# A change to a kernel

A Trainium2 kernel in Tile for eight cores. Each change is traced through the code before it is run; then its result is given, and at the end why.

## The inputs

From the reference program:

~~~python
kernel_name = 'mk_seq_preln_d1_jaxref_r8_d914cf'
_drawn_inputs = setup_float32
def setup_float32(seed: int=0):
    np.random.seed(seed)
    _w = jnp.asarray
    def _L0_attn_setup():
        import jax, jax.numpy as jnp
        import numpy as np
        N_HEADS = 16
        HEAD_DIM = 64
        DIM = 128
        BATCH = 2
        SEQ = 256
        key = jax.random.key(0)
        ks = jax.random.split(key, 6)
        hd = N_HEADS * HEAD_DIM
        scale_in = 1.0 / np.sqrt(DIM)
        scale_out = 1.0 / np.sqrt(hd)
        return {'x': jax.random.normal(ks[0], (BATCH, SEQ, DIM), dtype=jnp.float32), 'Wq': jax.random.normal(ks[1], (DIM, hd), dtype=jnp.float32) * scale_in, 'Wk': jax.random.normal(ks[2], (DIM, hd), dtype=jnp.float32) * scale_in, 'Wv': jax.random.normal(ks[3], (DIM, hd), dtype=jnp.float32) * scale_in, 'Wo': jax.random.normal(ks[4], (hd, DIM), dtype=jnp.float32) * scale_out, 'bo': jnp.zeros((DIM,), dtype=jnp.float32)}
    _L0_attn_in = _L0_attn_setup()
    def _L0_ffn_setup():
        import jax, jax.numpy as jnp
        import numpy as np
        NUM_EXPERTS = 160
        TOP_K = 8
        ROUTED_SCALE = 2.5
        HIDDEN = 128
        INTER = 64
        key = jax.random.key(0)
        ks = jax.random.split(key, 7)
        B, S = (1, 256)
        return {'hidden_states': jax.random.normal(ks[0], (B, S, HIDDEN), dtype=jnp.float32), 'router_w': jax.random.normal(ks[1], (NUM_EXPERTS, HIDDEN), dtype=jnp.float32) * 0.02, 'expert_bias': jnp.zeros((NUM_EXPERTS,), dtype=jnp.float32), 'w_gate': jax.random.normal(ks[2], (NUM_EXPERTS, INTER, HIDDEN), dtype=jnp.float32) * 0.02, 'w_down': jax.random.normal(ks[3], (NUM_EXPERTS, HIDDEN, INTER), dtype=jnp.float32) * 0.02, 'w_gate_shared': jax.random.normal(ks[4], (INTER, HIDDEN), dtype=jnp.float32) * 0.02, 'w_down_shared': jax.random.normal(ks[5], (HIDDEN, INTER), dtype=jnp.float32) * 0.02}
    _L0_ffn_in = _L0_ffn_setup()
    _d = {'L0_attn_x': _L0_attn_in['x'], 'L0_attn_Wq': _L0_attn_in['Wq'], 'L0_attn_Wk': _L0_attn_in['Wk'], 'L0_attn_Wv': _L0_attn_in['Wv'], 'L0_attn_Wo': _L0_attn_in['Wo'], 'L0_attn_bo': _L0_attn_in['bo'], 'L0_ffn_router_w': _L0_ffn_in['router_w'], 'L0_ffn_expert_bias': _L0_ffn_in['expert_bias'], 'L0_ffn_w_gate': _L0_ffn_in['w_gate'], 'L0_ffn_w_down': _L0_ffn_in['w_down'], 'L0_ffn_w_gate_shared': _L0_ffn_in['w_gate_shared'], 'L0_ffn_w_down_shared': _L0_ffn_in['w_down_shared']}
    _x0 = _d['L0_attn_x']
    _d['L0_attn_x'] = jax.random.normal(jax.random.fold_in(jax.random.key(0), 1), (16, 256, 128), dtype=_x0.dtype)
    del _x0
    return _d
def setup_float32(seed=0):
    import zlib
    import numpy as np
    out = dict(_drawn_inputs(seed))
    spreads = {'L0_attn_bo': (0.0, 0.1), 'L0_ffn_expert_bias': (0.0, 0.578)}
    factors = {'L0_ffn_router_w': 3.685,
     'L0_ffn_w_gate': 3.522,
     'L0_ffn_w_down': 3.508,
     'L0_ffn_w_gate_shared': 3.117,
     'L0_ffn_w_down_shared': 3.07}
    for name, (base, spread) in spreads.items():
        noise = np.random.default_rng([zlib.crc32(name.encode()), seed]).standard_normal(out[name].shape)
        drawn = base * np.exp(spread * noise) if base else spread * noise
        out[name] = jnp.asarray(drawn.astype(out[name].dtype))
    for name, factor in factors.items():
        out[name] = (out[name] * factor).astype(out[name].dtype)
    return out
def setup_inputs():
    return {k: jnp.asarray(v).astype(jnp.bfloat16) for k, v in setup_float32(0).items()}
~~~

## The kernel

This version passes the check below.

~~~python
import re
import concourse.bass as bass
from concourse import mybir
from concourse.masks import make_identity
BF = mybir.dt.bfloat16
F32 = mybir.dt.float32
ACTF = mybir.ActivationFunctionType
ALU = mybir.AluOpType
AX = mybir.AxisListType
ORDER = """
Ln1 xT0 xTc0 Lo1 k02 q01 k02e q02 q01e v10 q02e q03 v10e k01 q03e wg1 Lm1 k01e k00 A6 wg1e k00e A2 xT1 E6 q00 xTc1 wg0 q00e v01 E2 k03 wg0e
A1 v11 v01e k03e wd1 E1 k11 v11e v00 A3 k11e v00e A0 B6 E3 wd1e v20 Na6 k12 Nb6 q11 v20e k12e A4 E0 wd0 q11e B3 B2 E4 wd0e sw Na3 A7 swc B0
Na2 E7 Nb3 A5 Nb2 q13 Na0 E5 k10 Nb0 B1 q13e B4 A13 k10e Na1 Na4 A9 Nb1 E13 v30 Nb4 k13 v30e v31 k13e T0 v31e E9 B5 q10 T0e A15 q10e B7 Na5
v21 E15 Na7 O0 Nb5 Nb7 A11 v21e X0 A12 La0 E11 q12 B15 q12e T1 E12 A8 Na15 Lb0 B9 Nb15 E8 R0 T1e A10 B11 Na9 Rc0 E10 B12 Nb9 L0 A14 Na11
Na12 Lg0 B13 Nb11 E14 B10 Ka0 G0 Na10 Nb12 Th0 O1 Pb0 Nb10 U0 B14 Kb0 B8 Na13 Na14 G1 X1 Nb14 C0 Na8 Nb13 Nb8 S10 T3 C0e U1 G2 La1 T2 U2 T3e
G3 O3 Ss0 Lb1 U3 R1 G4 Rc1 T2e S11 L1 G5 U4 X3 M0 O2 U5 S20 Lg1 G6 M1 D0 Ss1 U6 M2 G7 X2 D1 M3 U7 G8 La2 D2 Th1 Pb1 Ka1 gt0 G9 U8 Kb1 D3 M4
U9 C1 G10 C1e Lb2 D4 M5 U10 R2 G11 Rc2 Sx0 S12 M6 L2 G12 U11 S21 M7 D5 U12 G13 Lg2 M8 D6 Th2 La3 U13 G14 Ka2 D7 U14 M9 G15 D8 Lb3 U15 gs0 R3
G16 Sx1 gt1 D9 M10 U16 G17 Rc3 M11 D10 Pb2 U17 M12 G18 D11 Kb2 U18 F0 L3 M13 G19 C2 Lg3 G20 U19 C2e M14 D12 U20 D13 M15 G21 FLa Th3 Pb3 S13
D14 U21 Ka3 G22 Kb3 D15 U22 M16 C3 G23 M17 Ss3 D16 U23 G24 M18 D17 U24 M19 G25 M20 D18 U25 G26 M21 D19 U26 G27 M22 D20 U27 C3e D21 M23 FLb
G28 M24 D22 U28 G29 M25 D23 U29 G30 M26 D24 U30 gs1 G31 FLc D25 gt2 M27 U31 D26 M28 G32 gt3 Ss2 gs3 G33 U32 D27 gs2 D28 U33 M29 G34 M30 D29
U34 F1 G35 M31 D30 U35 M32 D31 G36 M33 G37 U36 M34 D32 D33 U37 M35 G38 M36 D34 U38 G39 M37 D35 U39 D36 M38 S22 S23 D37 M39 D38 Sx2 D39 Sx3
F2 F3
"""
ENG = dict(p.split(":") for p in """
q00e:D k00e:A q01e:D k01e:A q02e:A k02e:A q03e:A k03e:D v00e:D v01e:A v10e:D v11e:D q10e:A k10e:A q11e:D k11e:A q12e:D k12e:D q13e:D k13e:A
v20e:A v21e:A v30e:D v31e:D wg0e:D wd0e:D wg1e:D wd1e:D T0e:D C0e:D T1e:D C1e:D T2e:D C2e:D T3e:D C3e:D
""".split())
SHIFT = 40.0
MESH = ("core_a", "core_b", "hbm")
def input_shard_spec():
    return {
        "L0_attn_x": (MESH, None, None),
        "L0_ffn_w_gate": (MESH, None, None),
        "L0_ffn_w_down": (MESH, None, None),
    }
def kernel(tc, ins, outs):
    nc = tc.nc
    x_in = ins["L0_attn_x"]
    out = outs[0]
    NT, NB, H, D, E, NP = 4, 2, 16, 64, 160, 8
    groups = [list(range(8))]
    from contextlib import ExitStack
    ctx = ExitStack()
    with ctx:
        const = ctx.enter_context(tc.tile_pool(name="const", bufs=1))
        work = ctx.enter_context(tc.tile_pool(name="work", bufs=4))
        pexp = ctx.enter_context(tc.tile_pool(name="pexp", bufs=5))
        cbp = ctx.enter_context(tc.tile_pool(name="cbp", bufs=12))
        moe = ctx.enter_context(tc.tile_pool(name="moe", bufs=3))
        dram = ctx.enter_context(tc.tile_pool(name="dram", bufs=1, space=bass.MemoryType.DRAM))
        ps2 = ctx.enter_context(tc.tile_pool(name="ps2", bufs=2, space=bass.MemoryType.PSUM))
        ps1 = ctx.enter_context(tc.tile_pool(name="ps1", bufs=4, space=bass.MemoryType.PSUM))
        eps = const.tile([128, 1], F32, name="eps")
        sq = const.tile([128, 1], F32, name="sq")
        nc.vector.memset(eps[:], 1e-5)
        nc.scalar.activation(sq[:], eps[:], ACTF.Sqrt)
        x_sb = const.tile([128, NT, 128], BF, name="x_sb")
        nc.sync.dma_start(out=x_sb[:, 0:2, :].rearrange("p t d -> p (t d)"), in_=x_in[0, :, :].rearrange("(p t) d -> p (t d)", t=2))
        nc.scalar.dma_start(out=x_sb[:, 2:4, :], in_=x_in[1, :, :].rearrange("(t p) d -> p t d", t=2))
        wq = const.tile([128, 1024], BF, name="wq")
        wk = const.tile([128, 1024], BF, name="wk")
        wv = const.tile([128, 1024], BF, name="wv")
        nc.scalar.dma_start(out=wq[:], in_=ins["L0_attn_Wq"][:, :])
        nc.sync.dma_start(out=wk[:], in_=ins["L0_attn_Wk"][:, :])
        nc.scalar.dma_start(out=wv[:], in_=ins["L0_attn_Wv"][:, :])
        wg_n = const.tile([128, 10, 128], BF, name="wg_n")
        nc.sync.dma_start(out=wg_n[:], in_=ins["L0_ffn_w_gate"][:, :, :].rearrange("e i h -> (e i) h").rearrange("(p f) h -> p f h", f=10))
        wd_n = const.tile([128, 20, 64], BF, name="wd_n")
        nc.sync.dma_start(out=wd_n[:], in_=ins["L0_ffn_w_down"][:, :, :].rearrange("e h i -> h e i"))
        bo_b = const.tile([128, 128], BF, name="bo_b")
        nc.sync.dma_start(out=bo_b[:], in_=ins["L0_attn_bo"][:].partition_broadcast(128))
        rw_a = const.tile([128, 128], BF, name="rw_a")
        rw_b = const.tile([128, 128], BF, name="rw_b")
        nc.sync.dma_start(out=rw_a[:], in_=ins["L0_ffn_router_w"][0:128, :])
        nc.gpsimd.memset(rw_b[:], 0.0)
        nc.sync.dma_start(out=rw_b[0:32, :], in_=ins["L0_ffn_router_w"][128:160, :])
        wo = const.tile([128, 8, 128], BF, name="wo")
        nc.sync.dma_start(out=wo[:], in_=ins["L0_attn_Wo"][:, :].rearrange("(k p) d -> p k d", p=128))
        wgs = const.tile([128, 128], BF, name="wgs")
        wds = const.tile([128, 128], BF, name="wds")
        nc.gpsimd.memset(wgs[64:128, :], 0.0)
        nc.gpsimd.memset(wds[:, 64:128], 0.0)
        nc.sync.dma_start(out=wgs[0:64, :], in_=ins["L0_ffn_w_gate_shared"][:, :])
        nc.sync.dma_start(out=wds[:, 0:64], in_=ins["L0_ffn_w_down_shared"][:, :])
        eb_b = const.tile([128, E], BF, name="eb_b")
        nc.sync.dma_start(out=eb_b[:], in_=ins["L0_ffn_expert_bias"][:].partition_broadcast(128))
        ident = const.tile([128, 128], BF, name="ident")
        make_identity(nc, ident[:])
        mhalf = const.tile([128, NT], F32, name="mhalf")
        warm = const.tile([128, 512], BF, name="warm")
        va = [[const.tile([128, 8, 65], BF, name=f"va{t}{h}") for h in range(2)] for t in range(NT)]
        xn = const.tile([128, NT, 128], BF, name="xn")
        xnT = [const.tile([128, 256], BF, name=f"xnT{b}") for b in range(NB)]
        wmine = [const.tile([128, 10, 128], BF, name=f"wmine{h}") for h in range(2)]
        wallg = const.tile([128, 8, 1280], BF, name="wallg")
        walld = const.tile([128, 8, 1280], BF, name="walld")
        qT = [[const.tile([128, 2, 256], BF, name=f"qT{b}{h}") for h in range(4)] for b in range(NB)]
        kT = [[const.tile([128, 2, 256], BF, name=f"kT{b}{h}") for h in range(4)] for b in range(NB)]
        xb = [const.tile([128, 128], F32, name=f"xb{g}") for g in range(NT)]
        smallT = const.tile([128, 4, 128], BF, name="smallT")
        x1 = [const.tile([128, 128], F32, name=f"x1{g}") for g in range(NT)]
        gs = [const.tile([128, 1], F32, name=f"gs{g}") for g in range(NT)]
        x2T = [const.tile([128, 128], BF, name=f"x2T{g}") for g in range(NT)]
        rcs = const.tile([128, NT, H], F32, name="rcs")
        ob = [const.tile([128, 2, 128], BF, name=f"ob{b}") for b in range(NB)]
        oall = [const.tile([128, 8, 256], BF, name="oall0")] + [const.tile([64, 8, 2, 128], BF, name=f"oall{i}") for i in (1, 2)]
        cw0 = const.tile([128, 208], BF, name="cw0")
        nc.gpsimd.memset(cw0[:, 160:208], 0.0)
        cdr = [dram.tile([E, 128], BF, name=f"cdr{g}") for g in range(1, NT)]
        cbq = []
        ones = const.tile([128, 128], BF, name="ones")
        good = const.tile([128, 2], BF, name="good")
        goods = const.tile([128, 8, 2], BF, name="goods")
        flag = const.tile([1, 1], mybir.dt.int32, name="flag")
        DQ = [nc.sync]
        st = {}
        def ln_stats(src, n, root=False):
            stt = work.tile([128, n, 6], F32, name="ln_st", tag="ln_st")
            for i in range(n):
                nc.vector.bn_stats(out=stt[:, i, :], in_=src[:, i, :])
            return ln_rest(stt, n, root)
        def ln_rest(stt, n, root=False):
            mv = work.tile([128, n, 2], F32, name="ln_mv", tag="ln_mv")
            for i in range(n):
                nc.vector.bn_aggr(out=mv[:, i, :], in_=stt[:, i, :])
            if root:
                sd = work.tile([128, n], F32, name="ln_sd", tag="ln_sd")
                nc.scalar.activation(sd[:], mv[:, :, 1], ACTF.Sqrt, bias=eps[:])
                return mv, sd
            ve = work.tile([128, n], F32, name="ln_ve", tag="ln_ve")
            nc.vector.tensor_scalar_add(ve[:], mv[:, :, 1], 1e-5)
            rs = work.tile([128, n], F32, name="ln_rs", tag="ln_rs")
            nc.gpsimd.tensor_tensor(out=rs[:], in0=ve[:], in1=mhalf[:, 0:n], op=ALU.pow)
            return mv, rs
        def ln_apply(src, dst, n, mv, rs, eng=nc.vector):
            for i in range(n):
                eng.tensor_scalar(
                    out=dst[:, i, :],
                    in0=src[:, i, :],
                    scalar1=mv[:, i, 0:1],
                    scalar2=rs[:, i : i + 1],
                    op0=ALU.subtract,
                    op1=ALU.mult,
                )
        def evac(n, dst, src):
            if ENG[n] == "A":
                nc.scalar.copy(dst, src)
            else:
                nc.vector.tensor_copy(dst, src)
        def Ln(b):
            stt = st["ln1"] = work.tile([128, 2, 6], F32, name="ln_st", tag="ln_st")
            for i in range(2):
                nc.vector.bn_stats(out=stt[:, i, :], in_=x_sb[:, 2 + i, :])
        def Lo(b):
            st["ln1"] = ln_rest(st["ln1"], 2)
        def Lm(b):
            ln_apply(x_sb[:, 2:4, :], xn[:, 2:4, :], 2, *st.pop("ln1"))
        def xT(b):
            pt = st["xT", b] = ps1.tile([128, 256], BF, name="pt", tag="one")
            for i in range(2):
                nc.tensor.transpose(pt[:, i * 128 : (i + 1) * 128], xn[:, 2 * b + i, :], ident[:])
        def xTc(b):
            nc.vector.tensor_copy(xnT[b][:], st.pop(("xT", b))[:])
        def q(b, u, w=wq, key="q"):
            ps = st[key, b, u] = ps1.tile([128, 2, 256], F32, name="qk", tag="one")
            for j in range(2):
                p = 2 * u + j
                nc.tensor.matmul(ps[:, j, :], lhsT=w[:, p * 128 : (p + 1) * 128], rhs=xnT[b][:], start=True, stop=True)
        def k(b, u):
            q(b, u, wk, "k")
        def qe(b, u):
            evac(f"q{b}{u}e", qT[b][u][:], st.pop(("q", b, u))[:])
        def ke(b, u):
            evac(f"k{b}{u}e", kT[b][u][:], st.pop(("k", b, u))[:])
        def v(t, h):
            ps = st["v", t, h] = ps1.tile([128, 512], F32, name="vv", tag="one")
            tt = t % 2 * 128
            nc.tensor.matmul(ps[:], lhsT=xnT[t // 2][:, tt : tt + 128], rhs=wv[:, h * 512 : (h + 1) * 512], start=True, stop=True)
        def ve(t, h):
            evac(f"v{t}{h}e", va[t][h][:, :, 0:64], st.pop(("v", t, h))[:].rearrange("p (h d) -> p h d", d=64))
        def wg(h):
            pw = st["wg", h] = ps1.tile([128, 5, 128], BF, name="pw", tag="one")
            for i in range(5):
                nc.tensor.transpose(pw[:, i, :], wg_n[:, 5 * h + i, :], ident[:])
        def wd(h):
            pw = st["wd", h] = ps1.tile([128, 5, 128], BF, name="pw", tag="one")
            for i in range(5):
                t = 5 * h + i
                nc.tensor.transpose(pw[:, i, :], wd_n[:, 2 * t : 2 * t + 2, :].rearrange("p a i -> p (a i)"), ident[:])
        def wge(h):
            view = wmine[0][:].rearrange("p k f -> p (k f)").rearrange("p (q f) -> p f q", f=10)
            evac(f"wg{h}e", view[:, 5 * h : 5 * h + 5, :], st.pop(("wg", h))[:])
            gather("g")
        def wde(h):
            evac(f"wd{h}e", wmine[1][:, 5 * h : 5 * h + 5, :], st.pop(("wd", h))[:])
            gather("d")
        def gather(which):
            st["n", which] = st.get(("n", which), 0) + 1
            for i, (w, dst) in enumerate((("g", wallg), ("d", walld))):
                if st.get(("n", w)) == 2 and (w == "g" or st.get(("n", "g")) == 3):
                    st["n", w] = 3
                    with tc.collective(replica_groups=groups, shared_outs=[dst[:]], sems=1) as cc:
                        (recv,) = cc.sems
                        inc = cc.remote_dma_broadcast_einops(
                            dst[:], wmine[i][:].rearrange("p k f -> p (k f)"), remote_sem=recv, repeat="R p f -> S p R f"
                        )
                        cc.wait_inc(recv, inc, acquire=[dst[:]])
        def sw():
            pr = st["sw"] = ps1.tile([128, 4, 128], BF, name="pr", tag="one")
            for i, w in enumerate((rw_a, rw_b, wgs, wds)):
                nc.tensor.transpose(pr[:, i, :], w[:], ident[:])
        def swc():
            pr = st.pop("sw")
            nc.vector.tensor_copy(smallT[:], pr[:])
        def A(n):
            g, u = divmod(n, 4)
            b, it = divmod(g, 2)
            ps = st["A", n] = ps2.tile([128, 2, 512], F32, name="s_ji", tag="two")
            for pp in range(2):
                for jt in range(2):
                    for o in range(2):
                        r = slice(64 * o, 64 * o + 64)
                        c0 = (2 * pp + jt) * 128
                        nc.tensor.matmul(
                            ps[:, o, c0 : c0 + 128],
                            lhsT=kT[b][u][r, pp, jt * 128 : jt * 128 + 128],
                            rhs=qT[b][u][r, pp, it * 128 : it * 128 + 128],
                            start=True,
                            stop=True,
                        )
        def E_(n):
            e = st["E", n] = pexp.tile([128, 2, 512], BF, name="pT", tag="pT")
            nc.scalar.activation(e[:], st.pop(("A", n))[:], ACTF.Exp, scale=0.125, bias=-SHIFT)
        def B(n):
            g, u = divmod(n, 4)
            b, it = divmod(g, 2)
            e = st.pop(("E", n))
            po = st["B", n] = ps1.tile([128, 4, 65], F32, name="po", tag="one")
            for c in range(4):
                pp, o = divmod(c, 2)
                h = 4 * u + c
                for jt in range(2):
                    c0 = (2 * pp + jt) * 128
                    nc.tensor.matmul(
                        po[:, c, :],
                        lhsT=e[:, o, c0 : c0 + 128],
                        rhs=va[2 * b + jt][h // 8][:, h % 8, :],
                        start=(jt == 0),
                        stop=(jt == 1),
                    )
        def Na(n):
            g, u = divmod(n, 4)
            nc.vector.reciprocal(rcs[:, g, 4 * u : 4 * u + 4].unsqueeze(2), st["B", n][:, :, 64:65])
        def Nb(n):
            g, u = divmod(n, 4)
            if ("at", g) not in st:
                st["at", g] = work.tile([128, 1024], BF, name="a_sb", tag="a_sb", bufs=4)
            nc.vector.tensor_tensor(
                out=st["at", g][:, u * 256 : (u + 1) * 256].rearrange("p (c d) -> p c d", d=64),
                in0=st.pop(("B", n))[:, :, 0:64],
                in1=rcs[:, g, 4 * u : 4 * u + 4].unsqueeze(2).to_broadcast([128, 4, 64]),
                op=ALU.mult,
            )
        def T(g):
            pa = st["T", g] = ps1.tile([128, 8, 128], BF, name="pa", tag="one")
            at = st.pop(("at", g))
            for i in range(8):
                nc.tensor.transpose(pa[:, i, :], at[:, i * 128 : (i + 1) * 128], ident[:])
        def Te(g):
            if "xb" not in st:
                st["xb"] = True
                for i in range(NT):
                    nc.gpsimd.tensor_tensor(out=xb[i][:], in0=x_sb[:, i, :], in1=bo_b[:], op=ALU.add)
            st["aT", g] = work.tile([128, 8, 128], BF, name="aT", tag="aT")
            evac(f"T{g}e", st["aT", g][:], st.pop(("T", g))[:])
        def O(g):
            aT = st.pop(("aT", g))
            pw_ = st["O", g] = ps1.tile([128, 128], F32, name="pwo", tag="one")
            for i in range(8):
                nc.tensor.matmul(pw_[:], lhsT=aT[:, i, :], rhs=wo[:, i, :], start=(i == 0), stop=(i == 7))
        def X(g):
            nc.vector.tensor_tensor(out=x1[g][:], in0=st.pop(("O", g))[:], in1=xb[g][:], op=ALU.add)
        def La(g):
            st["ln", g] = ln_stats(x1[g][:].unsqueeze(1), 1)
        def Lb(g):
            x2 = st["x2", g] = work.tile([128, 1, 128], BF, name="x2", tag="x2")
            ln_apply(x1[g][:].unsqueeze(1), x2, 1, *st.pop(("ln", g)))
        def R(g):
            pt = st["R", g] = ps1.tile([128, 128], BF, name="pt2", tag="one")
            nc.tensor.transpose(pt[:], st.pop(("x2", g))[:, 0, :], ident[:])
        def Rc(g):
            nc.vector.tensor_copy(x2T[g][:], st.pop(("R", g))[:])
        def L(g):
            pl = st["L", g] = ps1.tile([128, E], F32, name="pl", tag="one")
            nc.tensor.matmul(pl[:], lhsT=x2T[g][:], rhs=smallT[:].rearrange("p a f -> p (a f)")[:, 0:E], start=True, stop=True)
        def Lg(g):
            lg = st["lg", g] = work.tile([128, E], F32, name="lg", tag="lg")
            nc.vector.tensor_tensor(out=lg[:], in0=st.pop(("L", g))[:], in1=eb_b[:], op=ALU.add)
        def Th(g):
            th = st["th", g] = work.tile([128, E], F32, name="th", tag="th")
            nc.scalar.activation(th[:], st["lg", g][:], ACTF.Tanh, scale=0.5)
        def Pb(g):
            pb = st["pb", g] = work.tile([128, E], F32, name="pb", tag="pb")
            nc.scalar.activation(pb[:], st.pop(("th", g))[:], ACTF.Copy, scale=0.5, bias=0.5)
        def Ka(g):
            lg = st["lg", g]
            t8 = st["t8", g] = work.tile([128, 8], F32, name="t8", tag="t8")
            nc.vector.max(out=t8[:], in_=lg[:])
            rep = st["rep", g] = work.tile([128, E], F32, name="rep", tag="rep")
            nc.vector.match_replace(out=rep[:], in_to_replace=t8[:], in_values=lg[:], imm_value=-3.0e38)
        def Kb(g):
            rep, pb = st.pop(("rep", g)), st.pop(("pb", g))
            cw = st["cw", g] = cw0 if g == 0 else work.tile([128, E], BF, name="cw", tag="cw")
            if g == 0:
                view = cw[:, 0:160].rearrange("p (k q a) -> p a q k", a=2, q=10)
            else:
                view = cw[:].rearrange("p (q a k) -> p a q k", a=2, q=10)
            for a in range(2):
                nc.vector.scalar_tensor_tensor(
                    out=view[:, a, :, :],
                    in0=rep[:].rearrange("p (q k a) -> p q k a", k=8, a=2)[:, :, :, a],
                    scalar=-2.9e38,
                    in1=pb[:].rearrange("p (q k a) -> p q k a", k=8, a=2)[:, :, :, a],
                    op0=ALU.is_lt,
                    op1=ALU.mult,
                )
        def gt(g):
            t = st["gt", g] = work.tile([128, 8], F32, name="gtt", tag="gtt")
            nc.scalar.activation(t[:], st["t8", g][:], ACTF.Tanh, scale=0.5)
        def gs_(g):
            t = st.pop(("gt", g))
            nc.vector.tensor_scalar(out=t[:], in0=t[:], scalar1=0.5, scalar2=0.5, op0=ALU.mult, op1=ALU.add)
            nc.vector.tensor_reduce(out=gs[g][:], in_=t[:], op=ALU.add, axis=AX.X)
            nc.vector.tensor_scalar(out=gs[g][:], in0=gs[g][:], scalar1=1e-9, scalar2=0.4, op0=ALU.add, op1=ALU.mult)
            nc.vector.reciprocal(gs[g][:], gs[g][:])
        def C(g):
            cw = st.pop(("cw", g))
            if g == 0:
                pc = st["C", g] = ps1.tile([68, 8, 128], BF, name="pc", tag="one")
                for i in range(8):
                    nc.tensor.transpose(pc[:, i, :], cw[:, 20 * i : 20 * i + 68], ident[:])
            else:
                pc = st["C", g] = ps1.tile([80, 2, 128], BF, name="pc", tag="one")
                for i in range(2):
                    nc.tensor.transpose(pc[:, i, :], cw[:, 80 * i : 80 * i + 80], ident[:])
        def Ce(g):
            pc = st.pop(("C", g))
            if g == 0:
                crow = work.tile([20, 8, 128], BF, name="crow", tag="crow", bufs=1)
                evac(f"C{g}e", crow[:], pc[0:20, :, :])
                st["crow", g] = crow[:].rearrange("(q a) k t -> q a (k t)", a=2)
            else:
                c80 = work.tile([80, 2, 128], BF, name="c80", tag="c80")
                evac(f"C{g}e", c80[:], pc[:])
                DQ[-1].dma_start(out=cdr[g - 1][:].rearrange("(h r) t -> r h t", h=2), in_=c80[:])
                st["crow", g] = cdr[g - 1][:].rearrange("(q a k) t -> q a (k t)", a=2, k=8)
            spread()
        def spread():
            while len(cbq) < 40 and ("crow", len(cbq) // 10) in st and len(cbq) - pos["m"] < 12:
                crow, qq = st["crow", len(cbq) // 10], len(cbq) % 10
                cbt = cbp.tile([128, 8, 128], BF, name="cbt", tag="cbt")
                src = crow[qq].unsqueeze(1).to_broadcast([2, 64, 1024])
                DQ[-1].dma_start(out=cbt[:].rearrange("p k t -> p (k t)"), in_=src)
                cbq.append(cbt)
        def S1(g):
            z = st["S1", g] = ps1.tile([128, 128], F32, name="zs", tag="one")
            nc.tensor.matmul(z[:], lhsT=smallT[:, 2, :], rhs=x2T[g][:], start=True, stop=True)
        def Ss(g):
            s = st["ss", g] = moe.tile([128, 128], BF, name="ss", tag="ss", bufs=2)
            nc.scalar.activation(s[:], st.pop(("S1", g))[:], ACTF.Silu)
        def S2(g):
            ph = st["S2", g] = ps1.tile([128, 128], F32, name="ph", tag="one")
            nc.tensor.matmul(ph[:], lhsT=st.pop(("ss", g))[:], rhs=smallT[:, 3, :], start=True, stop=True)
        def Sx(g):
            nc.vector.tensor_tensor(out=x1[g][:], in0=st.pop(("S2", g))[:], in1=x1[g][:], op=ALU.add)
        def G(i):
            g, c = divmod(i, 10)
            z = st["z", i] = ps2.tile([128, 8, 128], F32, name="z", tag="two")
            for j in range(8):
                r, kk = divmod(8 * c + j, 10)
                nc.tensor.matmul(z[:, j, :], lhsT=wallg[:, r, kk * 128 : (kk + 1) * 128], rhs=x2T[g][:], start=True, stop=True)
        def U(i):
            s = st["s", i] = moe.tile([128, 8, 128], BF, name="s", tag="s", bufs=12)
            nc.scalar.activation(s[:], st.pop(("z", i))[:], ACTF.Silu)
        def M(i):
            hw = st["hw", i] = moe.tile([128, 8, 128], BF, name="hw", tag="hw")
            nc.vector.tensor_tensor(out=hw[:], in0=st.pop(("s", i))[:], in1=cbq[i][:], op=ALU.mult)
            pos["m"] = i + 1
            spread()
        def D_(i):
            g, c = divmod(i, 10)
            if c == 0:
                st["acc", g] = ps1.tile([128, 128], F32, name="acc", tag="one")
            hw = st.pop(("hw", i))
            for j in range(8):
                r, kk = divmod(8 * c + j, 10)
                nc.tensor.matmul(
                    st["acc", g][:],
                    lhsT=hw[:, j, :],
                    rhs=walld[:, r, kk * 128 : (kk + 1) * 128],
                    start=(c == 0 and j == 0),
                    stop=(c == 9 and j == 7),
                )
        def F(g):
            b, it = divmod(g, 2)
            nc.vector.scalar_tensor_tensor(
                out=ob[b][:, it, :], in0=st.pop(("acc", g))[:], scalar=gs[g][:], in1=x1[g][:], op0=ALU.mult, op1=ALU.add
            )
            if g == 0:
                return
            if g == 1:
                src, dst, pat = ob[0][:].rearrange("p a f -> p (a f)"), oall[0], "R p f -> S p R f"
                to = out[:, :, :].rearrange("(r b) (p t) d -> b p r (t d)", b=2, t=2)[0]
            else:
                src, dst, pat = ob[1][:, it, :], oall[g - 1], "R (p t) f -> S p R t f"
                to = out[:, :, :].rearrange("(r b) (i p t) d -> b i p r (t d)", b=2, i=2, t=2)[1, it]
            frm = dst[:] if g == 1 else dst[:].rearrange("p r t f -> p r (t f)")
            with tc.collective(replica_groups=groups, shared_outs=[dst[:]], sems=1) as cc:
                (recv,) = cc.sems
                inc = cc.remote_dma_broadcast_einops(dst[:], src, remote_sem=recv, repeat=pat, **({} if g == 1 else {"sizes": {"t": 2}}))
                cc.wait_inc(recv, inc, acquire=[dst[:]])
            (DQ[-1] if g == 3 else nc.gpsimd).dma_start(out=to, in_=frm)
        def FLa():
            mm = work.tile([128, 2], F32, name="mm", tag="mm")
            flat = rcs[:].rearrange("p g h -> p (g h)")
            nc.vector.tensor_reduce(out=mm[:, 0:1], in_=flat, op=ALU.max, axis=AX.X)
            nc.vector.tensor_reduce(out=mm[:, 1:2], in_=flat, op=ALU.min, axis=AX.X)
            nc.vector.tensor_scalar(out=mm[:, 0:1], in0=mm[:, 0:1], scalar1=2.0**90, scalar2=None, op0=ALU.is_le)
            nc.vector.scalar_tensor_tensor(
                out=good[:, 0:1], in0=mm[:, 1:2], scalar=2.0**-100, in1=mm[:, 0:1], op0=ALU.is_ge, op1=ALU.mult
            )
            with tc.collective(replica_groups=groups, shared_outs=[goods[:]], sems=1) as cc:
                (recv,) = cc.sems
                inc = cc.remote_dma_broadcast_einops(goods[:], good[:], remote_sem=recv, repeat="R p f -> S p R f")
                cc.wait_inc(recv, inc, acquire=[goods[:]])
        def FLb():
            pf = st["FL"] = ps1.tile([128, 16], F32, name="pf", tag="one")
            nc.tensor.matmul(pf[:], lhsT=ones[:], rhs=goods[:].rearrange("p r f -> p (r f)"), start=True, stop=True)
        def FLc():
            cnt = work.tile([1, 1], F32, name="cnt", tag="cnt")
            nc.vector.tensor_reduce(out=cnt[:], in_=st.pop("FL")[0:1, :], op=ALU.add, axis=AX.X)
            nc.vector.tensor_scalar(out=flag[:], in0=cnt[:], scalar1=1023.5, scalar2=None, op0=ALU.is_lt)
        def safe_attention(g):
            b, it = divmod(g, 2)
            at = st["at", g] = work.tile([128, 1024], BF, name="a_sb", tag="a_sb", bufs=4)
            for p in range(8):
                ps = ps2.tile([128, 2, 512], F32, name="s_ij", tag="two")
                for o in range(2):
                    r = slice(64 * o, 64 * o + 64)
                    nc.tensor.matmul(
                        ps[:, o, 0:256],
                        lhsT=qT[b][p // 2][r, p % 2, it * 128 : it * 128 + 128],
                        rhs=kT[b][p // 2][r, p % 2, :],
                        start=True,
                        stop=True,
                    )
                mx = work.tile([128, 2], F32, name="mx", tag="mx")
                nc.vector.tensor_reduce(out=mx[:], in_=ps[:, :, 0:256], op=ALU.max, axis=AX.X)
                nc.vector.tensor_scalar_mul(mx[:], mx[:], -0.125)
                e = pexp.tile([128, 2, 512], BF, name="pT", tag="pT")
                for o in range(2):
                    nc.scalar.activation(e[:, o, 0:256], ps[:, o, 0:256], ACTF.Exp, scale=0.125, bias=mx[:, o : o + 1])
                pe = ps1.tile([128, 4, 128], BF, name="pe", tag="one")
                for o in range(2):
                    for jt in range(2):
                        nc.tensor.transpose(pe[:, 2 * o + jt, :], e[:, o, jt * 128 : jt * 128 + 128], ident[:])
                eT = pexp.tile([128, 2, 512], BF, name="pT", tag="pT")
                nc.vector.tensor_copy(eT[:, 0, :], pe[:].rearrange("p a t -> p (a t)"))
                po = ps1.tile([128, 2, 65], F32, name="po", tag="one")
                for o in range(2):
                    h = 2 * p + o
                    for jt in range(2):
                        c0 = (2 * o + jt) * 128
                        nc.tensor.matmul(
                            po[:, o, :],
                            lhsT=eT[:, 0, c0 : c0 + 128],
                            rhs=va[2 * b + jt][h // 8][:, h % 8, :],
                            start=(jt == 0),
                            stop=(jt == 1),
                        )
                rc = work.tile([128, 2, 1], F32, name="rc", tag="rc")
                nc.vector.reciprocal(rc[:], po[:, :, 64:65])
                nc.vector.tensor_tensor(
                    out=at[:, p * 128 : (p + 1) * 128].rearrange("p (c d) -> p c d", d=64),
                    in0=po[:, :, 0:64],
                    in1=rc[:].to_broadcast([128, 2, 64]),
                    op=ALU.mult,
                )
        def redo():
            for key in [kk for kk in st if isinstance(kk, tuple) and kk[0] == "crow"]:
                st.pop(key)
            cbq.clear()
            DQ.append(nc.gpsimd)
            pos["m"] = 0
            for g in range(NT):
                safe_attention(g)
                for name in "T Te O X La Lb R Rc L Lg Th Pb Ka Kb C Ce S1 Ss S2 Sx gt gs".split():
                    stage[name](g)
                for i in range(10 * g, 10 * g + 10):
                    for name in "GUMD":
                        stage[name](i)
                F(g)
        pos = {"m": 0}
        stage = {
            "xT": xT, "xTc": xTc, "q": q, "k": k, "v": v, "qe": qe, "ke": ke, "ve": ve, "wg": wg, "wd": wd, "wge": wge, "wde": wde,
            "sw": sw, "swc": swc, "A": A, "E": E_, "B": B, "Na": Na, "Nb": Nb, "T": T, "Te": Te, "O": O, "X": X, "La": La, "Lb": Lb, "R": R,
            "Rc": Rc, "L": L, "Lg": Lg, "Th": Th, "Pb": Pb, "Ka": Ka, "Kb": Kb, "gt": gt, "gs": gs_, "C": C, "Ce": Ce, "S1": S1,
            "Ss": Ss, "S2": S2, "Sx": Sx, "G": G, "U": U, "M": M, "D": D_, "F": F,
        }
        stage |= {"Ln": Ln, "Lo": Lo, "Lm": Lm, "FLa": FLa, "FLb": FLb, "FLc": FLc}
        def run(name):
            m = re.fullmatch(r"(S[12]|[A-Za-z]+)(\d*)(e?)", name)
            fn, num, tail = m.groups()
            args = [int(c) for c in num] if fn in ("q", "k", "v") else [int(num)] if num else []
            stage[fn + tail](*args)
        EN = mybir.EngineType
        with tc.manual_schedule(engines={EN.PE, EN.Activation, EN.DVE, EN.Pool}):
            V, S = nc.vector.tensor_copy, nc.scalar.copy
            nc.vector.memset(mhalf[:], -0.5)
            nc.vector.memset(ones[:], 1.0)
            nc.vector.memset(good[:], 0.0)
            nc.vector.memset(warm[:], 0.0)
            for t in range(NT):
                for h in range(2):
                    nc.vector.memset(va[t][h][:, :, 64:65], 1.0)
            pwarm = ps2.tile([128, 2, 512], F32, name="pwarm", tag="two")
            for i in range(7):
                nc.tensor.matmul(pwarm[:, 0, :], lhsT=warm[:, 0:128], rhs=warm[:], start=True, stop=True)
            mv, sd = ln_stats(x_sb[:, 0:2, :], 2, root=True)
            nc.scalar.activation(sq[:], eps[:], ACTF.Exp)
            nc.vector.reciprocal(sd[:], sd[:])
            ln_apply(x_sb[:, 0:2, :], xn[:, 0:2, :], 2, mv, sd)
            for name in ORDER.split():
                run(name)
            bad = nc.values_load(flag[0:1, 0:1], min_val=0, max_val=1)
            with tc.If(bad > 0):
                redo()
~~~

## The check

Each version is built for the chip and then run in the instruction-level simulator with its race detector on. The run must end, and the outputs must be finite and agree with the reference within bounds. A version can fail by a data race, a semaphore race, a deadlock, NaN or inf, wrong values, a read of memory that it has not written, or a refusal by the build. The simulator fills memory that was never written with NaN and refuses most reads of bytes that still belong to an earlier tile. Tile gives a tile its slot at its first write; tiles of one tag take their slots in the order in which the code first writes them, while other ready work may be reordered; a deadlock over slots is found when the kernel is built.

## Change 1, to the kernel above

~~~diff
--- before.py
+++ after.py
@@ -8,22 +8,22 @@
 ALU = mybir.AluOpType
 AX = mybir.AxisListType
 ORDER = """
-Ln1 xT0 xTc0 Lo1 k02 q01 k02e q02 q01e v10 q02e q03 v10e k01 q03e wg1 Lm1 k01e k00 A6 wg1e k00e A2 xT1 E6 q00 xTc1 wg0 q00e v01 E2 k03 wg0e
-A1 v11 v01e k03e wd1 E1 k11 v11e v00 A3 k11e v00e A0 B6 E3 wd1e v20 Na6 k12 Nb6 q11 v20e k12e A4 E0 wd0 q11e B3 B2 E4 wd0e sw Na3 A7 swc B0
-Na2 E7 Nb3 A5 Nb2 q13 Na0 E5 k10 Nb0 B1 q13e B4 A13 k10e Na1 Na4 A9 Nb1 E13 v30 Nb4 k13 v30e v31 k13e T0 v31e E9 B5 q10 T0e A15 q10e B7 Na5
-v21 E15 Na7 O0 Nb5 Nb7 A11 v21e X0 A12 La0 E11 q12 B15 q12e T1 E12 A8 Na15 Lb0 B9 Nb15 E8 R0 T1e A10 B11 Na9 Rc0 E10 B12 Nb9 L0 A14 Na11
-Na12 Lg0 B13 Nb11 E14 B10 Ka0 G0 Na10 Nb12 Th0 O1 Pb0 Nb10 U0 B14 Kb0 B8 Na13 Na14 G1 X1 Nb14 C0 Na8 Nb13 Nb8 S10 T3 C0e U1 G2 La1 T2 U2 T3e
-G3 O3 Ss0 Lb1 U3 R1 G4 Rc1 T2e S11 L1 G5 U4 X3 M0 O2 U5 S20 Lg1 G6 M1 D0 Ss1 U6 M2 G7 X2 D1 M3 U7 G8 La2 D2 Th1 Pb1 Ka1 gt0 G9 U8 Kb1 D3 M4
-U9 C1 G10 C1e Lb2 D4 M5 U10 R2 G11 Rc2 Sx0 S12 M6 L2 G12 U11 S21 M7 D5 U12 G13 Lg2 M8 D6 Th2 La3 U13 G14 Ka2 D7 U14 M9 G15 D8 Lb3 U15 gs0 R3
-G16 Sx1 gt1 D9 M10 U16 G17 Rc3 M11 D10 Pb2 U17 M12 G18 D11 Kb2 U18 F0 L3 M13 G19 C2 Lg3 G20 U19 C2e M14 D12 U20 D13 M15 G21 FLa Th3 Pb3 S13
-D14 U21 Ka3 G22 Kb3 D15 U22 M16 C3 G23 M17 Ss3 D16 U23 G24 M18 D17 U24 M19 G25 M20 D18 U25 G26 M21 D19 U26 G27 M22 D20 U27 C3e D21 M23 FLb
-G28 M24 D22 U28 G29 M25 D23 U29 G30 M26 D24 U30 gs1 G31 FLc D25 gt2 M27 U31 D26 M28 G32 gt3 Ss2 gs3 G33 U32 D27 gs2 D28 U33 M29 G34 M30 D29
-U34 F1 G35 M31 D30 U35 M32 D31 G36 M33 G37 U36 M34 D32 D33 U37 M35 G38 M36 D34 U38 G39 M37 D35 U39 D36 M38 S22 S23 D37 M39 D38 Sx2 D39 Sx3
-F2 F3
+Ln1 xT0 xTc0 Lo1 k03 q01 k03e q03 q01e k02 q03e q02 k02e k00 q02e v11 Lm1 k01 v11e wg0 k00e A7 k01e wg0e A6 E7 xT1 wg1 xTc1 v10 wg1e E6 q00
+A3 v01 v10e E3 q12 q00e A2 k13 v01e q12e A1 E2 wd1 k13e B7 wd1e k12 E1 q13 Na7 v00 Nb7 A0 q13e v00e A4 k10 E0 k12e q10 B1 k10e B2 q10e A15
+Na1 Na2 E4 Nb1 B6 Nb2 v20 B3 Na6 v20e Nb6 B0 A10 Na3 E15 Na0 Nb3 v31 Nb0 v21 v31e B4 E10 T0 Na4 v21e A5 A8 T0e E5 q11 wd0 Nb4 O0 q11e E8 k11
+X0 A14 wd0e k11e A12 La0 B5 E14 v30 Na5 sw Nb5 B15 E12 v30e A11 T1 Na15 Lb0 E11 swc B12 T1e A13 R0 A9 Na12 E13 Nb15 B14 Rc0 Nb12 L0 O1 E9
+Na14 Lg0 Nb14 G0 Ka0 Th0 B8 Pb0 B13 X1 U0 Na8 B9 Kb0 G1 Na13 Nb8 B11 Nb13 B10 Na9 La1 C0 Nb9 U1 Na10 G2 C0e T3 Lb1 U2 Na11 Nb10 R1 G3 Rc1
+Nb11 S11 L1 T3e G4 U3 T2 Lg1 U4 O3 T2e S10 G5 Ss0 Ka1 Th1 G6 U5 M0 O2 M1 D0 Pb1 U6 G7 X2 Kb1 D1 X3 U7 M2 C1 G8 M3 D2 U8 La2 G9 M4 D3 C1e U9
+La3 G10 D4 M5 Ss1 U10 G11 Lb2 Lb3 D5 M6 U11 G12 M7 S21 R3 R2 U12 D6 Rc2 Sx1 G13 M8 S12 L2 Rc3 G14 U13 Lg2 M9 D7 U14 Ka2 S13 G15 L3 D8 Th2
+Lg3 Pb2 M10 G16 Ss3 Th3 U15 Ka3 S20 D9 Kb2 D10 gt3 M11 Pb3 U16 G17 Sx0 D11 M12 gt2 U17 C2 Kb3 G18 M13 D12 Ss2 U18 C2e S22 M14 G19 C3 D13 M15
+U19 G20 M16 D14 U20 G21 M17 D15 gt1 U21 C3e D16 M18 G22 M19 D17 U22 G23 D18 M20 U23 G24 M21 D19 U24 gs1 D20 G25 M22 G26 U25 M23 D21 D22 U26
+M24 G27 M25 D23 U27 FLa G28 D24 gt0 Sx2 U28 M26 G29 M27 D25 U29 G30 gs2 D26 gs3 U30 G31 M28 D27 U31 G32 M29 D28 U32 G33 M30 D29 F1 U33 M31
+G34 D30 M32 U34 G35 M33 D31 U35 gs0 G36 D32 M34 U36 G37 F2 F0 D33 M35 U37 G38 M36 D34 U38 G39 M37 D35 U39 FLb D36 M38 D37 M39 D38 S23 D39
+Sx3 FLc F3
 """
 ENG = dict(p.split(":") for p in """
-q00e:D k00e:A q01e:D k01e:A q02e:A k02e:A q03e:A k03e:D v00e:D v01e:A v10e:D v11e:D q10e:A k10e:A q11e:D k11e:A q12e:D k12e:D q13e:D k13e:A
-v20e:A v21e:A v30e:D v31e:D wg0e:D wd0e:D wg1e:D wd1e:D T0e:D C0e:D T1e:D C1e:D T2e:D C2e:D T3e:D C3e:D
+q00e:D k00e:D q01e:D k01e:A q02e:A k02e:D q03e:A k03e:A v00e:A v01e:A v10e:D v11e:A q10e:A k10e:D q11e:D k11e:A q12e:D k12e:D q13e:D k13e:D
+v20e:A v21e:D v30e:D v31e:D wg0e:D wd0e:D wg1e:D wd1e:D T0e:D C0e:D T1e:D C1e:A T2e:D C2e:D T3e:D C3e:D
 """.split())
 SHIFT = 40.0
 MESH = ("core_a", "core_b", "hbm")
~~~

### Trace

1. The diff has one hunk with two changed parts.
   - `ORDER`: the whole emission order changes. This touches PSUM tag "one" (`ps1`, 4 slots), tag "two" (`ps2`, 2 slots), the pools `pexp` (5), `hw` (3), `ss` (2), `s` (12) and `cbp` (12), and the order of the `F` stages and their collectives.
   - `ENG`: some evacuations move between Activation and DVE: `k00e`, `k02e`, `v00e`, `v11e`, `k10e`, `k13e`, `v21e`, `C1e`. Tiles and shapes stay the same.

2. `ENG` legality. `evac` uses `nc.scalar.copy` or `nc.vector.tensor_copy`, both from PSUM to SBUF. The Trainium skill's PSUM page lets both engines read PSUM at any dtype. `C1e:A` copies `pc[:]` of [80, 2, 128] into the SBUF tile `c80`, which is legal. Every key used by `evac` is present. Closed.

3. Does the start read anything early?
   - `A7` needs `kT[0][3]` and `qT[0][3]`; `k03e` and `q03e` come before it. `A6` follows `k02e` and `q02e`. `A1` follows `k01e` and `q01e`. `A0` and `A4` follow `k00e` and `q00e`.
   - `xT1` follows `Lm1`. `q12` follows `xTc1`.
   - `B7` reads `va[0][1]` and `va[1][1]`, written by `v01e` and `v11e`. `B1` reads `va[0][0]` and `va[1][0]`, written by `v00e` and `v10e`.
   - `B15` follows `v21e` and `v31e`; `B12` follows `v20e` and `v30e`. `A9` and `A13` follow `q11e` and `k11e`.
   - Each `B` follows its `E`. All sixteen A, E, B, Na and Nb names occur. Closed.

4. Could tag "one" exceed four slots early?
   - At `v00` the live tiles are B7, k12, q13, v00: four. `Nb7` then frees one.
   - At `C0` they are B9, B11, B10, C0: four. `Nb9` frees one.
   - At `D0` they are S11, O3, O2, acc0: four. `X2` frees O2.
   - At `R2` they are acc0, S21, R3, R2: four. `Rc2` frees one.
   - At `L2` they are acc0, R3, S12, L2. At `L3` they are acc0, S12, S13, L3. Both are four.

5. The late part keeps acc0 live until `F0`, which has moved far back, so it needs its own count.
   - `D10`: acc0, S12, S20, acc1. `Sx0` frees S20.
   - `C2`: acc0, S12, acc1, C2. `Ss2` and `C2e` free two.
   - `C3`: acc0, acc1, S22, C3. `C3e` frees C3.
   - `D20`: acc0, acc1, S22, acc2, four. `Sx2` and then `F1` free S22 and acc1.
   - `D30`: acc0, acc2, acc3. After `F2 F0` only acc3 remains; `FLb` and `S23` make three.

   The emission order is itself a schedule that never needs a fifth slot. No deadlock over this tag.

6. The other rotating pools.
   - "two": `G3 ... G4 U3` holds two tiles, as do `G13 ... G14 U13` and `G15 ... G16 ... U15`. Never three.
   - `pexp`: after `E0` the live set is 6, 3, 2, 1, 0, five; `B1` frees one. After `E11` it is 10, 8, 14, 12, 11, five; `B12` frees one. After `E13` and `E9` it is five again at most.
   - `hw`: `M7 D6 M8 M9` leaves 7, 8, 9, three, then `D7`. `M15 ... M16 D14 ... M17` peaks at 14, 15, 16 and then 15, 16, 17.
   - `ss`: ss0 and ss1, then `S21` frees ss1; `Ss3`, then `S20` frees ss0; `Ss2` is the second live tile. Two at most.
   - `cbp`: `spread()` is capped by `len(cbq) - pos["m"] < 12`. Before `M14`, `C1e` has supplied rows up to 19. `C2e` and `C3e` precede `M20` and `M30`.

   Closed.

7. The gathers. `wg0e`, then `wg1e`, sends wallg. `wd1e`, then `wd0e`, sends walld, since `st.get(("n", "g")) == 3` holds by then. `G0` and `D0` come later. Closed. `FLa` follows all `Na`, and `FLb` follows `FLa`. Closed.

8. The inputs of the `F` stages.
   - `F1`: `gt1`, `gs1`, `Sx1`, `D19` precede it.
   - `F2`: `gs2`, `Sx2`, `D29` precede it.
   - `F0`: `gt0`, `gs0`, `Sx0`, `D9` precede it.
   - `F3`: `gs3`, `Sx3`, `D39` precede it.

   The scalar and accumulator inputs are all written.

9. Is the output buffer of `F1` complete? The old order had `F0` before `F1`. The new one reads `... M30 D29 F1 U33 ...` and only later `... G37 F2 F0 D33 ...`.
   - `F(0)`: b=0, it=0 writes `ob[0][:, 0, :]` and does `if g == 0: return`.
   - `F(1)`: b=0, it=1 writes `ob[0][:, 1, :]`, then takes `src, dst, pat = ob[0][:].rearrange("p a f -> p (a f)"), oall[0], ...` and broadcasts all 256 columns.

   At `F1` only columns 128 to 255 have been written. Columns 0 to 127 have no writer yet.

10. Could Tile make the broadcast wait for `F0`? Its dependencies come from accesses already traced. `F0`'s write is traced after the broadcast's read, so it becomes a write after a read: `F0` waits for the broadcast rather than the reverse. The `redo()` branch has the right order but runs only if `bad > 0`, and it is emitted last. Nothing refills `ob[0]` and nothing sends it again on the normal path.

11. What do the unwritten bytes hold? `ob0` is a `const` tile, `bufs=1`, under its own name, with no earlier user of its bytes and no memset. `F1`'s write gives it its slot, so the tile exists and is half filled. By the check's description such memory holds NaN. The refusal described for bytes of an earlier tile does not apply, because there is none. The broadcast carries NaN from every core into `oall0`, and `nc.gpsimd.dma_start(out=to, in_=frm)` writes it to the even-row half (t=0) of each core's first batch in `out`.

12. Does `F0` race with that broadcast? Tile records the read of `ob[0]`, so `F0` is ordered after it. No race on this account.

13. Weighing. Slots, pools, gathers and operand order close. One fault is certain on every schedule: `F1` sends `ob[0]` before `F0` has filled its first half. The root is a read of a never-written half. The described simulator shows this as NaN moved to the output rather than as a refusal, so NaN is the forecast, with a report of an unwritten read as the close alternative.

Verdict before the run: it produces NaN or inf (chance of passing: 2 in 100).

### Result

The version read memory that it had not written, or went out of bounds.

~~~text
concourse.bass_interp.WorkerFailure: Worker process crashed during simulation: 1 (exit code 1), 2 (exit code 1), 4 (exit code 1), 5 (exit code 1), 6 (exit code 1), 7 (exit code 1)
Worker 1 raised RuntimeError: Attempt to read data for sbuf tensor ob0_207 (id: 73) accessed memory that's partially uninitialized
(The other workers' errors are in this exception's `raised`, and on stderr.)
~~~

## Trying a fix

Steps 9 to 11 found this fault. The message's `ob0_207` is `ob[0]`, read partially uninitialized by the broadcast in `F1` while `F0` still stands after `G37`. The repair tried here supplies `F0` before `F1`, and with it `gs0`, which `F0` reads and which now stands after `U35`.

~~~diff
--- before.py
+++ after.py
@@ -18,6 +18,6 @@
 Lg3 Pb2 M10 G16 Ss3 Th3 U15 Ka3 S20 D9 Kb2 D10 gt3 M11 Pb3 U16 G17 Sx0 D11 M12 gt2 U17 C2 Kb3 G18 M13 D12 Ss2 U18 C2e S22 M14 G19 C3 D13 M15
 U19 G20 M16 D14 U20 G21 M17 D15 gt1 U21 C3e D16 M18 G22 M19 D17 U22 G23 D18 M20 U23 G24 M21 D19 U24 gs1 D20 G25 M22 G26 U25 M23 D21 D22 U26
-M24 G27 M25 D23 U27 FLa G28 D24 gt0 Sx2 U28 M26 G29 M27 D25 U29 G30 gs2 D26 gs3 U30 G31 M28 D27 U31 G32 M29 D28 U32 G33 M30 D29 F1 U33 M31
-G34 D30 M32 U34 G35 M33 D31 U35 gs0 G36 D32 M34 U36 G37 F2 F0 D33 M35 U37 G38 M36 D34 U38 G39 M37 D35 U39 FLb D36 M38 D37 M39 D38 S23 D39
+M24 G27 M25 D23 U27 FLa G28 D24 gt0 Sx2 U28 M26 G29 M27 D25 U29 G30 gs2 D26 gs3 U30 G31 M28 D27 U31 G32 M29 D28 U32 G33 M30 D29 gs0 F0 F1 U33 M31
+G34 D30 M32 U34 G35 M33 D31 U35 G36 D32 M34 U36 G37 F2 D33 M35 U37 G38 M36 D34 U38 G39 M37 D35 U39 FLb D36 M38 D37 M39 D38 S23 D39
 Sx3 FLc F3
 """
~~~

`gt0`, `Sx0` and `D9` already precede the new place of `gs0 F0`, so both halves of `ob[0]` are written before `F1` sends them. The accumulator of group 0 is released earlier, so tag "one" cannot need more slots than before; at `D30` only two accumulators are live. The collectives keep their order `FLa`, `F1`, `F2`, `F3`. The remaining risk is a second fault of the long reordering that this read hid; recounts of the pools show none. Chance of passing: 90 in 100.

The patched version passed the check.

The pass confirms that writing both halves before the broadcast clears the refusal, and that this order needs no slot that Tile cannot give. It proves nothing for a chip, where the patched version was not run. The patch cures the fault and adds no wait beyond the one needed. It gives up the late places of `gs0` and `F0`; the rest of the new `ORDER` and all of `ENG` stay. `redo()` already runs `F(0)` before `F(1)`.

## Why change 1 failed

The deciding rule comes from the code: a send of the whole of `ob[0]` is tied to `g == 1`, so both halves must be written earlier in emission order. Tile keeps a write that is traced after a read behind that read; it cannot turn the two round. The old `ORDER` was protected only by `F0` standing before `F1`.

A chip would be affected too (not run): it would send whatever bytes stood there as half of each core's first batch, and nothing on the normal path sends `ob[0]` again.

The trace in hindsight. The forecast had the right cause and the wrong form. Steps 9 and 10 decided it, and they hold.

Step 13 is false in "NaN moved to the output rather than as a refusal": the simulator refused the read, so this read brought no NaN to an output. Step 11's "The broadcast carries NaN from every core" is false for the same reason. Both rested on a guess about how unwritten bytes show up. Step 13's close alternative was the actual report. Step 1's list of moved evacuations is incomplete: it leaves out `k03e`, which goes from DVE to Activation. Step 2's argument covers it, so nothing turns on it.

The recounted slot totals of the changed order hold: four at most in tag "one", five in `pexp`, three in `hw`, two in `ss`. The pass of the patched version bears out slots, at the build, and gathers, in the simulator, for its own order, which releases the first accumulator earlier. Change 1's own order, with acc0 still live, was built and reached the simulator, so it had no deadlock over slots; step 5's exact late counts rest on the recount.

To carry over. When a change reorders stages that fill parts of one buffer, find the stage that sends the whole buffer and check that every part is written before it in the new order, especially where the send is tied to a fixed index.
